# Two-layer transformer: windowed attention, learned memory, linear attention and routed experts

A Trainium2 kernel in Tile, and a series of changes to it. Each change is traced through the code, then its result is given.

The kernel handles 8,192 tokens in 16 groups of 512. The first phase normalises each group, runs windowed attention, and accumulates a gradient for a memory matrix, keeping each group's hidden features in `res`. The second phase applies the updated memory, gates and a feed-forward block, then writes tokens to DRAM and router logits to `lg`. `route` turns the logits into slot tables, `experts` gathers tokens by those tables, and a linear-attention phase followed by a second expert layer finishes the output. Tiles come from tagged pools whose slots rotate, and tracked reads and writes on tiles order the engines and DMAs.

## The inputs

The reference program's inputs, by name, type and shape:

~~~text
L0_attn_x: float32 [8, 1024, 256]
L0_attn_mem_W: float32 [256, 256]
L0_attn_mem_b: float32 [256]
L0_attn_P: float32 [10, 256]
L0_attn_Wi: float32 [256, 256]
L0_attn_bi: float32 [256]
L0_attn_Wl1: float32 [256, 256]
L0_attn_bl1: float32 [256]
L0_attn_Wl2: float32 [256, 256]
L0_attn_bl2: float32 [256]
L0_attn_Wo: float32 [256, 256]
L0_attn_bo: float32 [256]
L0_attn_fgate: float32 [1]
L0_attn_lrate: float32 [1]
L0_attn_Wg: float32 [256, 512]
L0_attn_bg: float32 [256]
L0_attn_W1: float32 [1024, 256]
L0_attn_b1: float32 [1024]
L0_attn_W2: float32 [256, 1024]
L0_attn_b2: float32 [256]
L0_attn_g1: float32 [256]
L0_attn_be1: float32 [256]
L0_attn_g2: float32 [256]
L0_attn_be2: float32 [256]
L0_attn_g3: float32 [256]
L0_attn_be3: float32 [256]
L0_ffn_gate_weight: float32 [8, 256]
L0_ffn_ln_gamma: float32 [256]
L0_ffn_ln_beta: float32 [256]
L0_ffn_wi: float32 [8, 256, 1024]
L0_ffn_wo: float32 [8, 1024, 256]
L0_ffn_conf_w1: float32 [128, 256]
L0_ffn_conf_b1: float32 [128]
L0_ffn_conf_w2: float32 [1, 128]
L0_ffn_conf_b2: float32 [1]
L0_ffn_comp_w: float32 [1, 256]
L0_ffn_comp_b: float32 [1]
L1_attn_W_qkv: float32 [768, 256]
L1_attn_W_out: float32 [256, 256]
L1_attn_b_out: float32 [256]
L1_ffn_wg: float32 [256, 8]
L1_ffn_w1: float32 [8, 256, 1024]
L1_ffn_b1: float32 [8, 1024]
L1_ffn_w2: float32 [8, 1024, 256]
L1_ffn_b2: float32 [8, 256]
~~~

## The kernel

This version passes the check below.

~~~python
from contextlib import ExitStack
import concourse.bass as bass
import concourse.tile as tile
from concourse import mybir
from concourse.masks import make_identity
from concourse._compat import with_exitstack
F32 = mybir.dt.float32
I32 = mybir.dt.int32
AF = mybir.ActivationFunctionType
ALU = mybir.AluOpType
AX = mybir.AxisListType
PSUM = bass.MemoryType.PSUM
DRAM = bass.MemoryType.DRAM
B, S, H = 8, 1024, 256
NTOK = B * S
P = 128
NT = NTOK // P
TG = 4
GT = TG * P
NG = NTOK // GT
GB = S // GT
HC = H // P
FF = 1024
FC = FF // P
WIN = 16
HALO = 32
SLOTS = 10
NE = 8
CAP0 = 2 * NTOK // NE // 4
CAP1 = NTOK // NE
EPS = 1e-5
EPS_ATT = 1e-6
EPS_NORM = 1e-12
NEG = -1e30
COLS = {}
_at = 0
for _n, _w in (("bi", HC), ("bl1", HC), ("bl2", HC), ("mem_b", HC), ("bo", HC), ("bg", HC),
               ("g1", HC), ("be1", HC), ("g2", HC), ("be2", HC), ("b1", FC)):
    COLS[_n] = (_at, _w)
    _at += _w
NCOL = _at
ROWS = ("g2", "be2", "b2", "g3", "be3", "gamma", "beta", "b_out")
def _rows(ap):
    return ap.rearrange("(j p) c -> p j c", p=P)
@with_exitstack
def sandwich_kernel(ctx: ExitStack, tc: tile.TileContext, a, out: bass.AP):
    nc = tc.nc
    const = ctx.enter_context(tc.tile_pool(name="const", bufs=1))
    res = ctx.enter_context(tc.tile_pool(name="res", bufs=NG + 2))
    keep = ctx.enter_context(tc.tile_pool(name="keep", bufs=1))
    small = ctx.enter_context(tc.tile_pool(name="small", bufs=4))
    dram = ctx.enter_context(tc.tile_pool(name="dram", bufs=1, space=DRAM))
    x1T_d = dram.tile([NG * P, HC * GT], F32, name="x1T_d")
    tok_d = dram.tile([NTOK, H], F32, name="tok_d")
    eo0_d = dram.tile([NE * CAP0, H], F32, name="eo0_d")
    xt_d = dram.tile([NTOK, H], F32, name="xt_d")
    eo1_d = dram.tile([NE * CAP1, H], F32, name="eo1_d")
    ident = const.tile([P, P], F32, name="ident")
    make_identity(nc, ident)
    ones = const.tile([P, P], F32, name="ones")
    nc.vector.memset(ones, 1.0)
    tri = const.tile([P, P], F32, name="tri")
    nc.gpsimd.affine_select(out=tri, in_=ones, pattern=[[1, P]], compare_op=ALU.is_gt,
                            fill=0.0, base=0, channel_multiplier=-1)
    mhalf = const.tile([P, TG], F32, name="mhalf")
    nc.vector.memset(mhalf, -0.5)
    mask = const.tile([P, HALO + P], F32, name="mask")
    nc.vector.memset(mask, 0.0)
    nc.gpsimd.affine_select(out=mask, in_=mask, pattern=[[1, HALO + P]], compare_op=ALU.is_ge,
                            fill=NEG, base=-(HALO - WIN), channel_multiplier=-1)
    nc.gpsimd.affine_select(out=mask, in_=mask, pattern=[[-1, HALO + P]], compare_op=ALU.is_ge,
                            fill=NEG, base=HALO, channel_multiplier=1)
    cols = const.tile([P, NCOL], F32, name="cols")
    nc.sync.dma_start(cols, a["cols"])
    rows = const.tile([P, len(ROWS), H], F32, name="rows")
    nc.scalar.dma_start(rows.rearrange("p r c -> p (r c)"),
                        a["rows"].rearrange("r c -> (r c)").partition_broadcast(P))
    scal = const.tile([P, 2], F32, name="scal")
    nc.sync.dma_start(scal, a["scal"].partition_broadcast(P))
    def col(name, i):
        at, _ = COLS[name]
        return cols[:, at + i : at + i + 1]
    def row(name):
        return rows[:, ROWS.index(name), :]
    def row4(name):
        return row(name).unsqueeze(1).to_broadcast([P, TG, H])
    bb = const.tile([P, H], F32, name="bb")
    nc.vector.tensor_add(bb, row("be2"), row("b2"))
    nbg = const.tile([P, HC], F32, name="nbg")
    nc.vector.tensor_scalar(nbg, cols[:, COLS["bg"][0] : COLS["bg"][0] + HC], -1.0, None, ALU.mult)
    desc = const.tile([P, NE], F32, name="desc")
    nc.gpsimd.iota(desc, pattern=[[-1, NE]], base=NE, channel_multiplier=0,
                   allow_small_or_imprecise_dtypes=True)
    iota_p = const.tile([P, P], F32, name="iota_p")
    nc.gpsimd.iota(iota_p, pattern=[[1, P]], base=0, channel_multiplier=0,
                   allow_small_or_imprecise_dtypes=True)
    tokid = const.tile([P, NT], F32, name="tokid")
    nc.gpsimd.iota(tokid, pattern=[[P, NT]], base=1, channel_multiplier=1,
                   allow_small_or_imprecise_dtypes=True)
    run = const.tile([P, NE, NT], F32, name="run")
    nc.vector.memset(run, 1.0)
    nc.vector.memset(run[:, :, 0:1], 0.0)
    lg = keep.tile([P, NT, NE], F32, name="lg")
    mr = keep.tile([P, NT, 2], F32, name="mr")
    def rsqrt(dst, src, n):
        nc.gpsimd.tensor_tensor(dst, src, mhalf[:, :n], ALU.pow)
    def ln_stats(views, tag):
        n = len(views)
        st = small.tile([P, n, 6], F32, tag=f"st{n}", name=f"st_{tag}")
        mv = small.tile([P, n, 2], F32, tag=f"mv_{tag}", name=f"mv_{tag}")
        ve = small.tile([P, n], F32, tag=f"ve{n}", name=f"ve_{tag}")
        rs = small.tile([P, n], F32, tag=f"rs_{tag}", name=f"rs_{tag}")
        for i, v in enumerate(views):
            nc.vector.bn_stats(st[:, i, :], v)
            nc.vector.bn_aggr(mv[:, i, :], st[:, i, :])
        nc.vector.tensor_scalar(ve, mv[:, :, 1], EPS, None, ALU.add)
        rsqrt(rs, ve, n)
        return mv, rs
    def ln_apply(dst, src, mv, rs, i):
        nc.vector.tensor_scalar(dst, src, mv[:, i, 0:1], rs[:, i : i + 1], ALU.subtract, ALU.mult)
    def layernorm(dst, src, tag):
        n = dst.shape[1]
        mv, rs = ln_stats([src[:, i, :] for i in range(n)], tag)
        for i in range(n):
            ln_apply(dst[:, i, :], src[:, i, :], mv, rs, i)
        return mv, rs
    def to_features(ps, src, evac, n=TG):
        for c in range(HC):
            t = ps.tile([P, n * P], F32, tag="tp", name="tp")
            for j in range(n):
                nc.tensor.transpose(t[:, j * P : (j + 1) * P], src[:, j, c * P : (c + 1) * P], ident)
            evac(c, t)
    def linear(ps, w, k_in, n_out, evac, n=GT):
        for o in range(n_out):
            t = ps.tile([P, n], F32, tag="mm", name="mm")
            for k, v in enumerate(k_in):
                nc.tensor.matmul(t, w[:, k, o * P : (o + 1) * P], v, start=(k == 0),
                                 stop=(k == len(k_in) - 1))
            evac(o, t)
    def load_w(pool, name, k, eng=None):
        w = pool.tile([P, k, a[name].shape[-1]], F32, name=f"w_{name}")
        (eng or nc.sync).dma_start(w, a[name].rearrange("(k p) o -> p k o", p=P))
        return w
    hddT = {}
    with ExitStack() as ph:
        wp = ph.enter_context(tc.tile_pool(name="w1", bufs=1))
        wi_ = load_w(wp, "WiT", HC, nc.scalar)
        wl1 = load_w(wp, "Wl1T", HC, nc.scalar)
        wl2 = load_w(wp, "Wl2T", HC, nc.scalar)
        wmem = load_w(keep, "memWT", HC, nc.scalar)
        grad = wp.tile([P, HC, H], F32, name="grad")
        efull = [wp.tile([P, 2 * P], F32, name=f"efull{i}") for i in range(4)]
        for e in efull:
            nc.gpsimd.memset(e[:, 0 : P - HALO], 0.0)
        p1 = ph.enter_context(tc.tile_pool(name="p1", bufs=1))
        p2 = ph.enter_context(tc.tile_pool(name="p2", bufs=2))
        p3 = ph.enter_context(tc.tile_pool(name="p3", bufs=3))
        ps2 = ph.enter_context(tc.tile_pool(name="ps2", bufs=2, space=PSUM))
        psm = ph.enter_context(tc.tile_pool(name="psm", bufs=3, space=PSUM))
        psg = ph.enter_context(tc.tile_pool(name="psg", bufs=1, space=PSUM))
        def memory_chain(src, n, hdst):
            N = n * P
            knT = p1.tile([P, HC, N], F32, tag="knT", name="knT")
            to_features(ps2, src, lambda c, t: nc.vector.tensor_copy(knT[:, c, :], t), n)
            kpT = p2.tile([P, HC, N], F32, tag="kpT", name="kpT")
            linear(psm, wi_, [knT[:, k, :] for k in range(HC)], HC,
                   lambda o, t: nc.scalar.activation(kpT[:, o, :], t, AF.Identity, bias=col("bi", o)), N)
            h1T = p1.tile([P, HC, N], F32, tag="h1T", name="h1T")
            linear(psm, wl1, [kpT[:, k, :] for k in range(HC)], HC,
                   lambda o, t: nc.scalar.activation(h1T[:, o, :], t, AF.Silu, bias=col("bl1", o)), N)
            linear(psm, wl2, [h1T[:, k, :] for k in range(HC)], HC,
                   lambda o, t: nc.scalar.activation(hdst[:, o, :], t, AF.Silu, bias=col("bl2", o)), N)
            dT = p1.tile([P, HC, N], F32, tag="dT", name="dT")
            linear(psm, wmem, [hdst[:, k, :] for k in range(HC)], HC,
                   lambda o, t: nc.vector.scalar_tensor_tensor(dT[:, o, :], t, col("mem_b", o), kpT[:, o, :],
                                                               ALU.add, ALU.subtract), N)
            return dT
        def to_tokens(srcT, n, tag):
            dst = p1.tile([P, n, H], F32, tag=tag, name=tag)
            for j0 in range(0, n, 2):
                m = min(2, n - j0)
                t = ps2.tile([P, m, H], F32, tag="tp", name="tp")
                for j in range(m):
                    for c in range(HC):
                        nc.tensor.transpose(t[:, j, c * P : (c + 1) * P],
                                            srcT[:, c, (j0 + j) * P : (j0 + j + 1) * P], ident)
                nc.scalar.copy(dst[:, j0 : j0 + m, :], t)
            return dst
        def accumulate(dtok, htok, n, k, first):
            g = psg.tile([P, HC, H], F32, tag="g", name="g")
            for j in range(HC):
                for i in range(n):
                    nc.tensor.matmul(g[:, j, :], htok[:k, i, j * P : (j + 1) * P], dtok[:k, i, :],
                                     start=(i == 0), stop=(i == n - 1))
            if first:
                nc.vector.tensor_copy(grad, g)
            else:
                nc.vector.tensor_add(grad, grad, g)
        pt = p1.tile([P, 1, H], F32, tag="pt", name="pt")
        nc.gpsimd.memset(pt, 0.0)
        nc.sync.dma_start(pt[:SLOTS, 0, :], a["P"])
        psq = p1.tile([P, H], F32, tag="psq", name="psq")
        pss = small.tile([P, 1], F32, tag="pss", name="pss")
        nc.scalar.activation(psq, pt[:, 0, :], AF.Square, accum_out=pss)
        psc = small.tile([P, 1], F32, tag="psc", name="psc")
        nc.vector.tensor_scalar(psc, pss, EPS_NORM * EPS_NORM, None, ALU.max)
        prn = small.tile([P, 1], F32, tag="prn", name="prn")
        rsqrt(prn, psc, 1)
        pkn = p1.tile([P, 1, H], F32, tag="pkn", name="pkn")
        nc.vector.tensor_scalar(pkn[:, 0, :], pt[:, 0, :], prn, None, ALU.mult)
        hP = p1.tile([P, HC, P], F32, tag="hP", name="hP")
        dP = memory_chain(pkn, 1, hP)
        dPt = to_tokens(dP, 1, "dtok")
        hPt = to_tokens(hP, 1, "htok")
        dPs = p1.tile([P, 1, H], F32, tag="dPs", name="dPs")
        nc.vector.tensor_scalar(dPs, dPt, float(B), None, ALU.mult)
        accumulate(dPs, hPt, 1, SLOTS, True)
        xn_prev = xnT_prev = None
        for g in range(NG):
            start = g % GB == 0
            xg = p2.tile([P, TG, H], F32, tag="xg", name="xg")
            nc.sync.dma_start(xg, _rows(a["x"][g * GT : (g + 1) * GT, :]))
            xn = p3.tile([P, TG, H], F32, tag="xn", name="xn")
            mv, rs = layernorm(xn, xg, "in")
            xnT = p2.tile([P, HC, HALO + GT], F32, tag="xnT", name="xnT")
            to_features(ps2, xn, lambda c, t: nc.scalar.copy(xnT[:, c, HALO:], t))
            if not start:
                nc.gpsimd.tensor_copy(xnT[:, :, :HALO], xnT_prev[:, :, GT:])
            ss = small.tile([P, TG], F32, tag="ss", name="ss")
            nc.vector.scalar_tensor_tensor(ss, mv[:, :, 1], float(H), rs, ALU.mult, ALU.mult)
            nc.vector.tensor_tensor(ss, ss, rs, ALU.mult)
            nc.vector.tensor_scalar(ss, ss, EPS_NORM * EPS_NORM, None, ALU.max)
            rn = small.tile([P, TG], F32, tag="rn", name="rn")
            rsqrt(rn, ss, TG)
            kn = p1.tile([P, TG, H], F32, tag="kn", name="kn")
            for j in range(TG):
                nc.vector.tensor_scalar(kn[:, j, :], xn[:, j, :], rn[:, j : j + 1], None, ALU.mult)
            hd = res.tile([P, HC, GT], F32, tag="res", name=f"hddT{g}")
            hddT[g] = hd
            dT = memory_chain(kn, TG, hd)
            yn = p2.tile([P, TG, H], F32, tag="yn", name="yn")
            for j in range(TG):
                first = start and j == 0
                off = HALO if first else 0
                q = HALO + j * P
                sp = ps2.tile([P, HALO + P], F32, tag="sc", name="sc")
                for c in range(HC):
                    nc.tensor.matmul(sp[:, off:], xnT[:, c, q : q + P],
                                     xnT[:, c, q - HALO + off : q + P], start=(c == 0), stop=(c == HC - 1))
                sm = p2.tile([P, HALO + P], F32, tag="sm", name="sm")
                nc.vector.scalar_tensor_tensor(sm[:, off:], sp[:, off:], float(H) ** -0.5, mask[:, off:],
                                               ALU.mult, ALU.add)
                nmx = small.tile([P, 1], F32, tag="nmx", name="nmx")
                nc.vector.tensor_reduce(nmx, sm[:, off:], AX.X, ALU.max, negate=True)
                ef = efull[(g * TG + j) % 4]
                den = small.tile([P, 1], F32, tag="den", name="den")
                nc.scalar.activation(ef[:, P - HALO + off :], sm[:, off:], AF.Exp, bias=nmx, accum_out=den)
                rd = small.tile([P, 1], F32, tag="rd", name="rd")
                nc.vector.reciprocal(rd, den)
                lo = 1 if first else 0
                te = ps2.tile([P, 2, P], F32, tag="tp", name="te")
                for h in range(lo, 2):
                    nc.tensor.transpose(te[:, h, :], ef[:, h * P : (h + 1) * P], ident)
                eT = p2.tile([P, 2, P], F32, tag="eT", name="eT")
                nc.vector.tensor_copy(eT[:, lo:, :], te[:, lo:, :])
                av = ps2.tile([P, H], F32, tag="sc", name="av")
                nc.tensor.matmul(av, eT[:, 1, :], xn[:, j, :], start=True, stop=first)
                if not first:
                    kprev = xn[:, j - 1, :] if j else xn_prev[:, TG - 1, :]
                    nc.tensor.matmul(av, eT[:, 0, :], kprev, start=False, stop=True)
                nc.vector.scalar_tensor_tensor(yn[:, j, :], av, rd, xn[:, j, :], ALU.mult, ALU.add)
            layernorm(yn, yn, "at")
            x1T = p2.tile([P, HC, GT], F32, tag="x1T", name="x1T")
            to_features(ps2, yn, lambda c, t: nc.vector.tensor_scalar(
                x1T[:, c, :], t, col("g1", c), col("be1", c), ALU.mult, ALU.add))
            nc.sync.dma_start(x1T_d[g * P : (g + 1) * P, :], x1T.rearrange("p c n -> p (c n)"))
            dtok = to_tokens(dT, TG, "dtok")
            htok = to_tokens(hd, TG, "htok")
            accumulate(dtok, htok, TG, P, False)
            xn_prev, xnT_prev = xn, xnT
        sc2 = small.tile([P, 2], F32, tag="sc2", name="sc2")
        nc.vector.tensor_scalar(sc2[:, 0:1], scal[:, 0:1], -1.0, 1.0, ALU.mult, ALU.add)
        nc.vector.tensor_scalar(sc2[:, 1:2], scal[:, 1:2], 2.0 / (B * (S + SLOTS) * H), None, ALU.mult)
        wnew = keep.tile([P, HC, H], F32, name="wnew")
        nc.vector.tensor_scalar(wnew, wmem, sc2[:, 0:1], None, ALU.mult)
        nc.vector.scalar_tensor_tensor(wnew, grad, sc2[:, 1:2], wnew, ALU.mult, ALU.add)
    xr = {}
    with ExitStack() as ph:
        wp = ph.enter_context(tc.tile_pool(name="w2", bufs=1))
        wo_ = load_w(wp, "WoT", HC, nc.scalar)
        wg_ = load_w(wp, "WgT", 2 * HC, nc.scalar)
        w1_ = load_w(wp, "W1T", HC, nc.scalar)
        w2_ = load_w(wp, "W2T", FC, nc.scalar)
        gw = load_w(wp, "gwT", HC, nc.scalar)
        p1 = ph.enter_context(tc.tile_pool(name="q1", bufs=1))
        p2 = ph.enter_context(tc.tile_pool(name="q2", bufs=2))
        pf = ph.enter_context(tc.tile_pool(name="qf", bufs=FC + 4))
        ps2 = ph.enter_context(tc.tile_pool(name="qs2", bufs=2, space=PSUM))
        psm = ph.enter_context(tc.tile_pool(name="qsm", bufs=3, space=PSUM))
        psl = ph.enter_context(tc.tile_pool(name="qsl", bufs=1, space=PSUM))
        for g in range(NG):
            hd = hddT.pop(g)
            xg = p2.tile([P, TG, H], F32, tag="xg", name="xg")
            nc.sync.dma_start(xg, _rows(a["x"][g * GT : (g + 1) * GT, :]))
            x1T = p2.tile([P, HC, GT], F32, tag="x1T", name="x1T")
            nc.sync.dma_start(x1T.rearrange("p c n -> p (c n)"), x1T_d[g * P : (g + 1) * P, :])
            meT = p1.tile([P, HC, GT], F32, tag="meT", name="meT")
            linear(psm, wnew, [hd[:, k, :] for k in range(HC)], HC,
                   lambda o, t: nc.scalar.activation(meT[:, o, :], t, AF.Identity, bias=col("mem_b", o)))
            moT = p2.tile([P, HC, GT], F32, tag="moT", name="moT")
            linear(psm, wo_, [meT[:, k, :] for k in range(HC)], HC,
                   lambda o, t: nc.scalar.activation(moT[:, o, :], t, AF.Identity, bias=col("bo", o)))
            ga = p1.tile([P, HC, GT], F32, tag="ga", name="ga")
            gn = p1.tile([P, HC, GT], F32, tag="gn", name="gn")
            def gates(o, t):
                nc.scalar.activation(ga[:, o, :], t, AF.Sigmoid, bias=col("bg", o))
                nc.scalar.activation(gn[:, o, :], t, AF.Sigmoid, bias=nbg[:, o : o + 1], scale=-1.0)
            linear(psm, wg_, [x1T[:, k, :] for k in range(HC)] + [moT[:, k, :] for k in range(HC)], HC, gates)
            nc.gpsimd.tensor_tensor(gn, gn, moT, ALU.mult)
            nc.vector.scalar_tensor_tensor(ga, ga, 1.0, x1T, ALU.add, ALU.mult)
            nc.gpsimd.tensor_tensor(ga, ga, gn, ALU.add)
            xh = p2.tile([P, TG, H], F32, tag="xh", name="xh")
            tps = []
            for j0 in range(0, TG, 2):
                t = ps2.tile([P, 2, H], F32, tag="tr", name="tr")
                for j in range(2):
                    for c in range(HC):
                        nc.tensor.transpose(t[:, j, c * P : (c + 1) * P],
                                            ga[:, c, (j0 + j) * P : (j0 + j + 1) * P], ident)
                tps += [t[:, 0, :], t[:, 1, :]]
            mv, rs = ln_stats(tps, "x2")
            for j in range(TG):
                ln_apply(xh[:, j, :], tps[j], mv, rs, j)
            x2T = p1.tile([P, HC, GT], F32, tag="x2T", name="x2T")
            to_features(ps2, xh, lambda c, t: nc.scalar.activation(
                x2T[:, c, :], t, AF.Identity, bias=col("be2", c), scale=col("g2", c)))
            nc.gpsimd.tensor_tensor(xh, xh, row4("g2"), ALU.mult)
            nc.gpsimd.tensor_tensor(xh, xh, bb.unsqueeze(1).to_broadcast([P, TG, H]), ALU.add)
            fT = [pf.tile([P, GT], F32, tag="fT", name="fT") for _ in range(FC)]
            linear(psm, w1_, [x2T[:, k, :] for k in range(HC)], FC,
                   lambda o, t: nc.scalar.activation(fT[o], t, AF.Silu, bias=col("b1", o)))
            for j in range(TG):
                t = psm.tile([P, H], F32, tag="mm", name="ff")
                for f in range(FC):
                    nc.tensor.matmul(t, fT[f][:, j * P : (j + 1) * P], w2_[:, f, :], start=(f == 0),
                                     stop=(f == FC - 1))
                nc.vector.tensor_add(xh[:, j, :], xh[:, j, :], t)
            layernorm(xh, xh, "ff")
            nc.vector.tensor_tensor(xh, xh, row4("g3"), ALU.mult)
            nc.vector.tensor_tensor(xh, xh, row4("be3"), ALU.add)
            layernorm(xh, xh, "l0")
            xa = res.tile([P, TG, H], F32, tag="res", name=f"xa{g}")
            xr[g] = xa
            nc.vector.tensor_tensor(xa, xg, xh, ALU.add)
            tk = p2.tile([P, TG, H], F32, tag="tk", name="tk")
            mv, rs = layernorm(tk, xa, "xm")
            nc.gpsimd.tensor_copy(mr[:, g * TG : (g + 1) * TG, 0], mv[:, :, 0])
            nc.gpsimd.tensor_copy(mr[:, g * TG : (g + 1) * TG, 1], rs)
            layernorm(tk, tk, "tk")
            nc.vector.tensor_tensor(tk, tk, row4("gamma"), ALU.mult)
            nc.vector.tensor_tensor(tk, tk, row4("beta"), ALU.add)
            nc.sync.dma_start(_rows(tok_d[g * GT : (g + 1) * GT, :]), tk)
            tkT = p1.tile([P, HC, GT], F32, tag="tkT", name="tkT")
            to_features(ps2, tk, lambda c, t: nc.scalar.copy(tkT[:, c, :], t))
            router(nc, psl, lg, tkT, gw, g)
    didx0 = keep.tile([P, NE * CAP0 // P], I32, name="didx0")
    gidx = keep.tile([P, NT], I32, name="gidx")
    wt = keep.tile([P, NT], F32, name="wt")
    env = (tc, nc, ones, tri, run, desc, iota_p, tokid)
    route(env, lg, CAP0, didx0, gidx, wt)
    experts(tc, nc, ident, tok_d, didx0, CAP0, a["wi"], a["wo"], AF.Gelu, None, None, eo0_d)
    with ExitStack() as ph:
        wp = ph.enter_context(tc.tile_pool(name="w3", bufs=1))
        wqkv = load_w(wp, "WqkvT", HC)
        wout = load_w(wp, "WoutT", HC)
        wg2 = load_w(wp, "wg", HC)
        p1 = ph.enter_context(tc.tile_pool(name="r1", bufs=1))
        p2 = ph.enter_context(tc.tile_pool(name="r2", bufs=2))
        p3 = ph.enter_context(tc.tile_pool(name="r3", bufs=3))
        pk = ph.enter_context(tc.tile_pool(name="rk", bufs=S // P + 4))
        ps2 = ph.enter_context(tc.tile_pool(name="rs2", bufs=2, space=PSUM))
        psm = ph.enter_context(tc.tile_pool(name="rsm", bufs=3, space=PSUM))
        psk = ph.enter_context(tc.tile_pool(name="rsk", bufs=1, space=PSUM))
        for b in range(B):
            xT = []
            kvs = []
            for gg in range(GB):
                g = b * GB + gg
                xa = xr[g]
                eo = p3.tile([P, TG, H], F32, tag="eo", name="eo")
                for j in range(TG):
                    t = g * TG + j
                    gather(nc, eo[:, j, :], eo0_d, gidx[:, t : t + 1])
                xm = p2.tile([P, TG, H], F32, tag="xm", name="xm")
                for j in range(TG):
                    t = g * TG + j
                    nc.vector.tensor_scalar(xm[:, j, :], xa[:, j, :], mr[:, t, 0:1], mr[:, t, 1:2],
                                            ALU.subtract, ALU.mult)
                    nc.vector.scalar_tensor_tensor(xm[:, j, :], eo[:, j, :], wt[:, t : t + 1], xm[:, j, :],
                                                   ALU.mult, ALU.add)
                layernorm(xm, xm, "mo")
                nc.gpsimd.tensor_tensor(xa, xa, xm, ALU.add)
                layernorm(xm, xa, "la")
                xnT = p3.tile([P, HC, GT], F32, tag="xnT", name="xnT")
                to_features(ps2, xm, lambda c, t: nc.scalar.copy(xnT[:, c, :], t))
                xT.append(xnT)
                for j in range(TG):
                    t = psm.tile([P, 2 * H], F32, tag="mm", name="kv")
                    for c in range(HC):
                        nc.tensor.matmul(t, xnT[:, c, j * P : (j + 1) * P], wqkv[:, c, H:], start=(c == 0),
                                         stop=(c == HC - 1))
                    kv = pk.tile([P, 2 * H], F32, tag="kv", name="kv")
                    nc.vector.tensor_scalar(kv[:, :H], t[:, :H], 0.0, EPS_ATT, ALU.max, ALU.add)
                    nc.scalar.copy(kv[:, H:], t[:, H:])
                    kvs.append(kv)
            n = len(kvs)
            pkv = psk.tile([P, HC, H], F32, tag="pkv", name="pkv")
            pks = psk.tile([P, HC], F32, tag="pks", name="pks")
            for c in range(HC):
                for i, kv in enumerate(kvs):
                    nc.tensor.matmul(pkv[:, c, :], kv[:, H + c * P : H + (c + 1) * P], kv[:, :H],
                                     start=(i == 0), stop=(i == n - 1))
            for c in range(HC):
                for i, kv in enumerate(kvs):
                    nc.tensor.matmul(pks[:, c : c + 1], kv[:, c * P : (c + 1) * P], ones[:, 0:1],
                                     start=(i == 0), stop=(i == n - 1))
            vk = p1.tile([P, HC, H], F32, tag="vk", name="vk")
            nc.vector.tensor_copy(vk, pkv)
            mo = p2.tile([P, HC, H + 1], F32, tag="mo", name="mo")
            for d in range(HC):
                t = psm.tile([P, H], F32, tag="mm", name="mo")
                for c in range(HC):
                    nc.tensor.matmul(t, vk[:, c, d * P : (d + 1) * P], wout[:, c, :], start=(c == 0),
                                     stop=(c == HC - 1))
                nc.scalar.copy(mo[:, d, :H], t)
                nc.vector.tensor_copy(mo[:, d, H : H + 1], pks[:, d : d + 1])
            for gg in range(GB):
                g = b * GB + gg
                xa = xr[g]
                qT = p2.tile([P, HC, GT], F32, tag="qT", name="qT")
                linear(psm, wqkv, [xT[gg][:, k, :] for k in range(HC)], HC,
                       lambda o, t: nc.vector.tensor_scalar(qT[:, o, :], t, 0.0, EPS_ATT, ALU.max, ALU.add))
                at = p2.tile([P, TG, H], F32, tag="at", name="at")
                for j in range(TG):
                    t = psm.tile([P, H + 1], F32, tag="mm", name="at")
                    for d in range(HC):
                        nc.tensor.matmul(t, qT[:, d, j * P : (j + 1) * P], mo[:, d, :], start=(d == 0),
                                         stop=(d == HC - 1))
                    z = small.tile([P, 2], F32, tag="z", name="z")
                    nc.vector.tensor_scalar(z[:, 0:1], t[:, H : H + 1], EPS_ATT, None, ALU.add)
                    nc.vector.reciprocal(z[:, 1:2], z[:, 0:1])
                    nc.vector.scalar_tensor_tensor(at[:, j, :], t[:, :H], z[:, 1:2], row("b_out"),
                                                   ALU.mult, ALU.add)
                layernorm(at, at, "ao")
                nc.gpsimd.tensor_tensor(xa, xa, at, ALU.add)
                layernorm(at, xa, "xt")
                nc.sync.dma_start(_rows(xt_d[g * GT : (g + 1) * GT, :]), at)
                xtT = p2.tile([P, HC, GT], F32, tag="xtT", name="xtT")
                to_features(ps2, at, lambda c, t: nc.scalar.copy(xtT[:, c, :], t))
                router(nc, psk, lg, xtT, wg2, g)
    didx1 = keep.tile([P, NE * CAP1 // P], I32, name="didx1")
    route(env, lg, CAP1, didx1, gidx, wt)
    experts(tc, nc, ident, xt_d, didx1, CAP1, a["w1"], a["w2"], AF.Relu, a["eb1"], a["eb2"], eo1_d)
    with ExitStack() as ph:
        p3 = ph.enter_context(tc.tile_pool(name="s3", bufs=3))
        for g in range(NG):
            xa = xr[g]
            eo = p3.tile([P, TG, H], F32, tag="eo", name="eo")
            for j in range(TG):
                t = g * TG + j
                gather(nc, eo[:, j, :], eo1_d, gidx[:, t : t + 1])
                nc.vector.tensor_scalar(eo[:, j, :], eo[:, j, :], wt[:, t : t + 1], None, ALU.mult)
            layernorm(eo, eo, "fo")
            nc.vector.tensor_tensor(eo, xa, eo, ALU.add)
            nc.sync.dma_start(_rows(out[g * GT : (g + 1) * GT, :]), eo)
def gather(nc, dst, src, idx):
    nc.gpsimd.indirect_dma_start(out=dst, out_offset=None, in_=src,
                                 in_offset=bass.IndirectOffsetOnAxis(ap=idx, axis=0),
                                 bounds_check=src.shape[0] - 1, oob_is_err=False)
def router(nc, ps, lg, xT, w, g):
    t = ps.tile([P, TG, NE], F32, tag="lg", name="lgp")
    for j in range(TG):
        for c in range(HC):
            nc.tensor.matmul(t[:, j, :], xT[:, c, j * P : (j + 1) * P], w[:, c, :], start=(c == 0),
                             stop=(c == HC - 1))
    nc.vector.tensor_copy(lg[:, g * TG : (g + 1) * TG, :], t)
def route(env, lg, cap, didx, gidx, wt):
    tc, nc, ones, tri, run, desc, iota_p, tokid = env
    nb = NE * cap // P
    with ExitStack() as ph:
        p1 = ph.enter_context(tc.tile_pool(name="t1", bufs=1))
        p4 = ph.enter_context(tc.tile_pool(name="t4", bufs=4))
        ps = ph.enter_context(tc.tile_pool(name="ts", bufs=1, space=PSUM))
        full = [P, NT, NE]
        def b3(v):
            return v.unsqueeze(2).to_broadcast(full)
        mx = p1.tile([P, NT], F32, name="mx")
        nc.vector.tensor_reduce(mx, lg, AX.X, ALU.max)
        d = p1.tile(full, F32, name="d")
        nc.vector.tensor_tensor(d, lg, b3(mx), ALU.subtract)
        e = p1.tile(full, F32, name="e")
        nc.scalar.activation(e, d, AF.Exp)
        r = p1.tile([P, NT], F32, name="r")
        nc.vector.tensor_reduce(r, e, AX.X, ALU.add)
        nc.vector.reciprocal(r, r)
        oh = p1.tile(full, F32, name="oh")
        nc.vector.scalar_tensor_tensor(oh, d, 0.0, desc.unsqueeze(1).to_broadcast(full), ALU.is_equal, ALU.mult)
        m2 = p1.tile([P, NT], F32, name="m2")
        nc.vector.tensor_reduce(m2, oh, AX.X, ALU.max)
        nc.vector.tensor_tensor(oh, oh, b3(m2), ALU.is_equal)
        ohf = oh.rearrange("p t e -> p (t e)")
        pin = ps.tile(full, F32, name="pin")
        nc.tensor.matmul(pin.rearrange("p t e -> p (t e)"), tri, ohf, start=True, stop=True)
        ptot = ps.tile(full, F32, name="ptot")
        nc.tensor.matmul(ptot.rearrange("p t e -> p (t e)"), ones, ohf, start=True, stop=True)
        tot = p1.tile([P, NE, NT], F32, name="tot")
        nc.vector.tensor_copy(tot, ptot.rearrange("p t e -> p e t"))
        cs = p1.tile([P, NE, NT], F32, name="cs")
        nc.vector.tensor_tensor_scan(cs.rearrange("p e t -> p (e t)"), run.rearrange("p e t -> p (e t)"),
                                     tot.rearrange("p e t -> p (e t)"), 0.0, ALU.mult, ALU.add)
        nc.vector.tensor_tensor(cs, cs, tot, ALU.subtract)
        pos = p1.tile(full, F32, name="pos")
        nc.vector.tensor_tensor(pos, pin, cs.rearrange("p e t -> p t e"), ALU.add)
        nc.vector.tensor_tensor(pos, pos, oh, ALU.mult)
        rank = p1.tile([P, NT], F32, name="rank")
        nc.vector.tensor_reduce(rank, pos, AX.X, ALU.add)
        kp = p1.tile([P, NT], F32, name="kp")
        nc.vector.tensor_scalar(kp, rank, float(cap), None, ALU.is_lt)
        nc.vector.tensor_tensor(wt, r, kp, ALU.mult)
        eb = p1.tile([P, NT], F32, name="eb")
        nc.vector.tensor_scalar(eb, m2, -float(cap), float(NE * cap), ALU.mult, ALU.add)
        sl = p1.tile([P, NT], F32, name="sl")
        nc.vector.scalar_tensor_tensor(sl, rank, float(cap - 1), eb, ALU.min, ALU.add)
        nc.vector.tensor_copy(gidx, sl)
        far = float(1 << 20)
        nc.vector.tensor_scalar(kp, kp, -far, far, ALU.mult, ALU.add)
        nc.vector.tensor_tensor(sl, rank, eb, ALU.add)
        nc.vector.tensor_tensor(sl, sl, kp, ALU.add)
        si = p1.tile([P, NT], I32, name="si")
        nc.vector.tensor_copy(si, sl)
        lo = p1.tile([P, NT], I32, name="lo")
        nc.vector.tensor_scalar(lo, si, P - 1, None, ALU.bitwise_and)
        hi = p1.tile([P, NT], I32, name="hi")
        nc.vector.tensor_scalar(hi, si, 7, None, ALU.arith_shift_right)
        lof = p1.tile([P, NT], F32, name="lof")
        nc.vector.tensor_copy(lof, lo)
        hif = p1.tile([P, NT], F32, name="hif")
        nc.vector.tensor_copy(hif, hi)
        tab = ps.tile([P, nb], F32, name="tab")
        for t in range(NT):
            one = p4.tile([P, P], F32, tag="one", name="one")
            nc.vector.tensor_scalar(one, iota_p, lof[:, t : t + 1], None, ALU.is_equal)
            val = p4.tile([P, nb], F32, tag="val", name="val")
            nc.vector.tensor_scalar(val, iota_p[:, :nb], hif[:, t : t + 1], tokid[:, t : t + 1],
                                    ALU.is_equal, ALU.mult)
            nc.tensor.matmul(tab, one, val, start=(t == 0), stop=(t == NT - 1))
        tf = p1.tile([P, nb], F32, name="tf")
        nc.vector.tensor_scalar(tf, tab, -1.0, 0.0, ALU.add, ALU.max)
        nc.vector.tensor_copy(didx, tf)
def experts(tc, nc, ident, src, didx, cap, w1, w2, act, b1, b2, dst):
    with ExitStack() as ph:
        p2 = ph.enter_context(tc.tile_pool(name="e2", bufs=2))
        pc = ph.enter_context(tc.tile_pool(name="ec", bufs=1))
        p3 = ph.enter_context(tc.tile_pool(name="e3", bufs=3))
        pf = ph.enter_context(tc.tile_pool(name="ef", bufs=FC + 4))
        pst = ph.enter_context(tc.tile_pool(name="est", bufs=2, space=PSUM))
        psh = ph.enter_context(tc.tile_pool(name="esh", bufs=3, space=PSUM))
        pso = ph.enter_context(tc.tile_pool(name="eso", bufs=3, space=PSUM))
        if b1 is not None:
            b1c = pc.tile([P, NE * FC], F32, name="b1c")
            nc.sync.dma_start(b1c, b1)
        for e in range(NE):
            wa = p2.tile([P, HC, FF], F32, tag="wa", name="wa")
            nc.sync.dma_start(wa, w1[e].rearrange("(k p) f -> p k f", p=P))
            wb = p2.tile([P, FC, H], F32, tag="wb", name="wb")
            nc.scalar.dma_start(wb, w2[e].rearrange("(k p) f -> p k f", p=P))
            if b2 is not None:
                b2r = p2.tile([P, H], F32, tag="b2r", name="b2r")
                nc.sync.dma_start(b2r, b2[e].partition_broadcast(P))
            for q in range(cap // GT):
                s0 = e * cap + q * GT
                d = p3.tile([P, TG, H], F32, tag="d", name="d")
                for j in range(TG):
                    i = s0 // P + j
                    gather(nc, d[:, j, :], src, didx[:, i : i + 1])
                dT = p2.tile([P, HC, GT], F32, tag="dT", name="dT")
                for c in range(HC):
                    t = pst.tile([P, GT], F32, tag="tp", name="tp")
                    for j in range(TG):
                        nc.tensor.transpose(t[:, j * P : (j + 1) * P], d[:, j, c * P : (c + 1) * P], ident)
                    nc.vector.tensor_copy(dT[:, c, :], t)
                hT = []
                for f in range(FC):
                    t = psh.tile([P, GT], F32, tag="h", name="h")
                    for c in range(HC):
                        nc.tensor.matmul(t, wa[:, c, f * P : (f + 1) * P], dT[:, c, :], start=(c == 0),
                                         stop=(c == HC - 1))
                    h = pf.tile([P, GT], F32, tag="hT", name="hT")
                    if b1 is None:
                        nc.scalar.activation(h, t, act)
                    else:
                        nc.scalar.activation(h, t, act, bias=b1c[:, e * FC + f : e * FC + f + 1])
                    hT.append(h)
                o = p2.tile([P, TG, H], F32, tag="o", name="o")
                for j in range(TG):
                    t = pso.tile([P, H], F32, tag="o", name="op")
                    for f in range(FC):
                        nc.tensor.matmul(t, hT[f][:, j * P : (j + 1) * P], wb[:, f, :], start=(f == 0),
                                         stop=(f == FC - 1))
                    if b2 is None:
                        nc.vector.tensor_copy(o[:, j, :], t)
                    else:
                        nc.vector.tensor_add(o[:, j, :], t, b2r)
                nc.sync.dma_start(_rows(dst[s0 : s0 + GT, :]), o)
def _layout(i):
    import numpy as np
    def c(x):
        return np.ascontiguousarray(np.asarray(x))
    A = {k[len("L0_attn_"):]: np.asarray(v) for k, v in i.items() if k.startswith("L0_attn_")}
    F = {k[len("L0_ffn_"):]: np.asarray(v) for k, v in i.items() if k.startswith("L0_ffn_")}
    by_partition = [A[n].reshape(-1, P).T for n in COLS]
    by_row = {"g2": A["g2"], "be2": A["be2"], "b2": A["b2"], "g3": A["g3"], "be3": A["be3"],
              "gamma": F["ln_gamma"], "beta": F["ln_beta"], "b_out": np.asarray(i["L1_attn_b_out"])}
    return {
        "x": c(A["x"].reshape(NTOK, H)),
        "P": c(A["P"]),
        "WiT": c(A["Wi"].T), "Wl1T": c(A["Wl1"].T), "Wl2T": c(A["Wl2"].T), "memWT": c(A["mem_W"].T),
        "WoT": c(A["Wo"].T), "WgT": c(A["Wg"].T), "W1T": c(A["W1"].T), "W2T": c(A["W2"].T),
        "cols": c(np.concatenate(by_partition, axis=1)),
        "rows": c(np.stack([by_row[n] for n in ROWS])),
        "scal": c(np.concatenate([A["fgate"], A["lrate"]])),
        "gwT": c(F["gate_weight"].T), "wi": c(F["wi"]), "wo": c(F["wo"]),
        "WqkvT": c(np.asarray(i["L1_attn_W_qkv"]).T), "WoutT": c(np.asarray(i["L1_attn_W_out"]).T),
        "wg": c(i["L1_ffn_wg"]), "w1": c(i["L1_ffn_w1"]), "w2": c(i["L1_ffn_w2"]),
        "eb1": c(np.asarray(i["L1_ffn_b1"]).reshape(NE * FC, P).T), "eb2": c(i["L1_ffn_b2"]),
    }
def kernel(**inputs):
    import concourse.bacc as _bacc
    from concourse.bass_utils import run_bass_kernel_spmd as _run
    nc = _bacc.Bacc("TRN2", target_bir_lowering=False, num_devices=1)
    arrays, args = {}, {}
    for name, v in _layout(inputs).items():
        arrays[f"in_{name}_dram"] = v
        args[name] = nc.dram_tensor(f"in_{name}_dram", v.shape, mybir.dt.from_np(v.dtype), kind="ExternalInput").ap()
    out = nc.dram_tensor("out_0_dram", (NTOK, H), F32, kind="ExternalOutput").ap()
    with tile.TileContext(nc) as tc:
        sandwich_kernel(tc, args, out)
    r = _run(nc, [arrays], core_ids=[0])
    return r.results[0]["out_0_dram"].reshape(B, S, H)
~~~

## The check

Each version is built for the chip and then run in the instruction-level simulator with its race detector on. The run must end, and the outputs must be finite and agree with the reference within bounds. A version can fail by a data race (a PSUM bank conflict among them), a semaphore race, a deadlock, NaN or inf, wrong values, a read of memory that it has not written, or a refusal by the build. The simulator fills memory that was never written with NaN and refuses most reads of bytes that still belong to an earlier tile. Tile gives a tile its slot at its first write; tiles of one tag take their slots in the order in which the code first writes them, while other ready work may be reordered; a deadlock over slots is found when the kernel is built.

## Change 1, to the kernel above

~~~diff
--- before.py
+++ after.py
@@ -26,7 +26,7 @@
 HALO = 32
 SLOTS = 10
 NE = 8
-CAP0 = 2 * NTOK // NE // 4
+CAP0 = int(2.0 * (4 * 512) / NE)
 CAP1 = NTOK // NE
 EPS = 1e-5
 EPS_ATT = 1e-6
@@ -160,17 +160,17 @@
         psg = ph.enter_context(tc.tile_pool(name="psg", bufs=1, space=PSUM))
         def memory_chain(src, n, hdst):
             N = n * P
-            knT = p1.tile([P, HC, N], F32, tag="knT", name="knT")
+            knT = p2.tile([P, HC, N], F32, tag="knT", name="knT")
             to_features(ps2, src, lambda c, t: nc.vector.tensor_copy(knT[:, c, :], t), n)
             kpT = p2.tile([P, HC, N], F32, tag="kpT", name="kpT")
             linear(psm, wi_, [knT[:, k, :] for k in range(HC)], HC,
                    lambda o, t: nc.scalar.activation(kpT[:, o, :], t, AF.Identity, bias=col("bi", o)), N)
-            h1T = p1.tile([P, HC, N], F32, tag="h1T", name="h1T")
+            h1T = p2.tile([P, HC, N], F32, tag="h1T", name="h1T")
             linear(psm, wl1, [kpT[:, k, :] for k in range(HC)], HC,
                    lambda o, t: nc.scalar.activation(h1T[:, o, :], t, AF.Silu, bias=col("bl1", o)), N)
             linear(psm, wl2, [h1T[:, k, :] for k in range(HC)], HC,
                    lambda o, t: nc.scalar.activation(hdst[:, o, :], t, AF.Silu, bias=col("bl2", o)), N)
-            dT = p1.tile([P, HC, N], F32, tag="dT", name="dT")
+            dT = p2.tile([P, HC, N], F32, tag="dT", name="dT")
             linear(psm, wmem, [hdst[:, k, :] for k in range(HC)], HC,
                    lambda o, t: nc.vector.scalar_tensor_tensor(dT[:, o, :], t, col("mem_b", o), kpT[:, o, :],
                                                                ALU.add, ALU.subtract), N)
@@ -196,23 +196,23 @@
                 nc.vector.tensor_copy(grad, g)
             else:
                 nc.vector.tensor_add(grad, grad, g)
-        pt = p1.tile([P, 1, H], F32, tag="pt", name="pt")
+        pt = p2.tile([P, 1, H], F32, tag="xg", name="pt")
         nc.gpsimd.memset(pt, 0.0)
         nc.sync.dma_start(pt[:SLOTS, 0, :], a["P"])
-        psq = p1.tile([P, H], F32, tag="psq", name="psq")
+        psq = p2.tile([P, H], F32, tag="kn", name="psq")
         pss = small.tile([P, 1], F32, tag="pss", name="pss")
         nc.scalar.activation(psq, pt[:, 0, :], AF.Square, accum_out=pss)
         psc = small.tile([P, 1], F32, tag="psc", name="psc")
         nc.vector.tensor_scalar(psc, pss, EPS_NORM * EPS_NORM, None, ALU.max)
         prn = small.tile([P, 1], F32, tag="prn", name="prn")
         rsqrt(prn, psc, 1)
-        pkn = p1.tile([P, 1, H], F32, tag="pkn", name="pkn")
+        pkn = p2.tile([P, 1, H], F32, tag="yn", name="pkn")
         nc.vector.tensor_scalar(pkn[:, 0, :], pt[:, 0, :], prn, None, ALU.mult)
-        hP = p1.tile([P, HC, P], F32, tag="hP", name="hP")
+        hP = p2.tile([P, HC, P], F32, tag="x1T", name="hP")
         dP = memory_chain(pkn, 1, hP)
         dPt = to_tokens(dP, 1, "dtok")
         hPt = to_tokens(hP, 1, "htok")
-        dPs = p1.tile([P, 1, H], F32, tag="dPs", name="dPs")
+        dPs = p2.tile([P, 1, H], F32, tag="kn", name="dPs")
         nc.vector.tensor_scalar(dPs, dPt, float(B), None, ALU.mult)
         accumulate(dPs, hPt, 1, SLOTS, True)
         xn_prev = xnT_prev = None
@@ -232,7 +232,7 @@
             nc.vector.tensor_scalar(ss, ss, EPS_NORM * EPS_NORM, None, ALU.max)
             rn = small.tile([P, TG], F32, tag="rn", name="rn")
             rsqrt(rn, ss, TG)
-            kn = p1.tile([P, TG, H], F32, tag="kn", name="kn")
+            kn = p2.tile([P, TG, H], F32, tag="kn", name="kn")
             for j in range(TG):
                 nc.vector.tensor_scalar(kn[:, j, :], xn[:, j, :], rn[:, j : j + 1], None, ALU.mult)
             hd = res.tile([P, HC, GT], F32, tag="res", name=f"hddT{g}")
~~~

The change rewrites the `CAP0` expression, moves `knT`, `h1T`, `dT` and `kn` to the two-slot pool `p2`, and puts `pt`, `psq`, `pkn`, `hP` and `dPs` under tags of the group loop. Two things are to be checked: whether the first phase's pools together fit each partition of SBUF, and whether `psq`, `dPs` and `kn` take and release the `kn` slots without a circular wait.

Sizes here are bytes per partition, small tiles padded to 32. `const` holds 14,464, `res` 18 × 4,096 = 73,728, `keep` 7,552, `small` 4 × 1,216 = 4,864 and `w1` 12,288: 112,896 together. `p1` is left with `dtok` and `htok`, 8,192. `p2` has eight tags of 4,096 plus `xnT` 4,352, `sm` 640 and `eT` 1,024, so two slots each cost 77,568. `p3` adds 3 × 4,096 = 12,288. The sum is 210,944, or 206 KiB, inside the roughly 208 KiB that the Trainium skill's page on SBUF gives as usable. `CAP0` evaluates to 512 in both forms.

`psq` is written first under `kn` and `dPs` second, so each finds a free slot. Group 0's `kn` waits for the `AF.Square` activation, the sole access to `psq`. Group 1's waits for the two `accumulate` matmuls that read `dPs`, whose inputs descend from `pt` and `pkn`, never from a loop `kn`. Later groups wait for the eight transposes of two groups earlier. Every wait points backwards in the code, so no circle forms.

Verdict: it passes the check.

Result: the version passed the check.

## Change 2, on top of change 1

~~~diff
--- before.py
+++ after.py
@@ -196,10 +196,10 @@
                 nc.vector.tensor_copy(grad, g)
             else:
                 nc.vector.tensor_add(grad, grad, g)
-        pt = p2.tile([P, 1, H], F32, tag="xg", name="pt")
+        pt = p1.tile([P, 1, H], F32, tag="pt", name="pt")
         nc.gpsimd.memset(pt, 0.0)
         nc.sync.dma_start(pt[:SLOTS, 0, :], a["P"])
-        psq = p2.tile([P, H], F32, tag="kn", name="psq")
+        psq = p1.tile([P, H], F32, tag="psq", name="psq")
         pss = small.tile([P, 1], F32, tag="pss", name="pss")
         nc.scalar.activation(psq, pt[:, 0, :], AF.Square, accum_out=pss)
         psc = small.tile([P, 1], F32, tag="psc", name="psc")
@@ -232,7 +232,7 @@
             nc.vector.tensor_scalar(ss, ss, EPS_NORM * EPS_NORM, None, ALU.max)
             rn = small.tile([P, TG], F32, tag="rn", name="rn")
             rsqrt(rn, ss, TG)
-            kn = p2.tile([P, TG, H], F32, tag="kn", name="kn")
+            kn = p1.tile([P, TG, H], F32, tag="kn", name="kn")
             for j in range(TG):
                 nc.vector.tensor_scalar(kn[:, j, :], xn[:, j, :], rn[:, j : j + 1], None, ALU.mult)
             hd = res.tile([P, HC, GT], F32, tag="res", name=f"hddT{g}")
~~~

The change gives `pt` and `psq` their own tags in `p1` and moves the loop's `kn` from `p2` to `p1`, leaving `dPs` under `kn` in `p2`. Two things are to be checked: whether each group's `kn` is fully read by `memory_chain` before the next group writes its single slot, and whether the slots of `p1` and `p2` fit in SBUF with the other open pools.

Each group's `kn` is filled by four `tensor_scalar` calls and read only inside `memory_chain`, where `to_features` issues HC × TG = 8 transposes of `src`. Those transposes need `tp` slots in PSUM, which `nc.vector.tensor_copy(knT[:, c, :], t)` empties, and `knT` has two slots. All of this stands in the code before the next group's first `kn` write, and none of it reads that next tile. The one slot is therefore released by work that can always proceed, and the next write waits for it.

Per partition, `p1` holds `dtok`, `htok` and `kn` at 4,096 and `pt` and `psq` at 1,024: 14,336. In `p2` the `kn` tag now serves only `dPs`, 1,024, beside seven tags of 4,096 and 6,016 for `xnT`, `sm` and `eT`; two slots make 71,424. `const`, `res`, `keep`, `small` and `w1` take 14,464 + 73,728 + 7,552 + 4,864 + 12,288 = 112,896, and `p3` takes 12,288. The total is 210,944 bytes, 206 KiB, below the roughly 208 KiB stated on the Trainium skill's SBUF page.

Verdict: it passes the check.

Result: the version passed the check.

## Change 3, on top of change 1

~~~diff
--- before.py
+++ after.py
@@ -26,7 +26,7 @@
 HALO = 32
 SLOTS = 10
 NE = 8
-CAP0 = int(2.0 * (4 * 512) / NE)
+CAP0 = 2 * NTOK // NE // 4
 CAP1 = NTOK // NE
 EPS = 1e-5
 EPS_ATT = 1e-6
@@ -160,7 +160,7 @@
         psg = ph.enter_context(tc.tile_pool(name="psg", bufs=1, space=PSUM))
         def memory_chain(src, n, hdst):
             N = n * P
-            knT = p2.tile([P, HC, N], F32, tag="knT", name="knT")
+            knT = p1.tile([P, HC, N], F32, tag="knT", name="knT")
             to_features(ps2, src, lambda c, t: nc.vector.tensor_copy(knT[:, c, :], t), n)
             kpT = p2.tile([P, HC, N], F32, tag="kpT", name="kpT")
             linear(psm, wi_, [knT[:, k, :] for k in range(HC)], HC,
@@ -212,7 +212,7 @@
         dP = memory_chain(pkn, 1, hP)
         dPt = to_tokens(dP, 1, "dtok")
         hPt = to_tokens(hP, 1, "htok")
-        dPs = p2.tile([P, 1, H], F32, tag="kn", name="dPs")
+        dPs = p1.tile([P, 1, H], F32, tag="dPs", name="dPs")
         nc.vector.tensor_scalar(dPs, dPt, float(B), None, ALU.mult)
         accumulate(dPs, hPt, 1, SLOTS, True)
         xn_prev = xnT_prev = None
@@ -232,7 +232,7 @@
             nc.vector.tensor_scalar(ss, ss, EPS_NORM * EPS_NORM, None, ALU.max)
             rn = small.tile([P, TG], F32, tag="rn", name="rn")
             rsqrt(rn, ss, TG)
-            kn = p2.tile([P, TG, H], F32, tag="kn", name="kn")
+            kn = p1.tile([P, TG, H], F32, tag="kn", name="kn")
             for j in range(TG):
                 nc.vector.tensor_scalar(kn[:, j, :], xn[:, j, :], rn[:, j : j + 1], None, ALU.mult)
             hd = res.tile([P, HC, GT], F32, tag="res", name=f"hddT{g}")
~~~

The change restores the earlier `CAP0` expression and returns `knT`, `dPs` and `kn` to the one-slot pool `p1`, while `h1T`, `dT` and the borrowed tags stay in `p2`. Two things are to be checked: whether the single slots of `knT` and `kn` are released before each next group's first write, and whether `CAP0` has the value that `didx0`, `eo0_d` and the group count in `experts` require.

In each group `knT` gets two `tensor_copy` writes and is read by the four matmuls of `linear(psm, wi_, ...)`, which produce `kpT`. `kn` gets four `tensor_scalar` writes and is read by eight transposes. These readers depend on `tp` and `mm` slots of PSUM that the same call's evacuations free, and on no later group's tile. The next group's first write to either slot waits for them, so both single slots hold their data until it is consumed. `dPs` has a tag of its own, read by two matmuls in `accumulate`.

`2 * NTOK // NE // 4` is 16,384 // 8 // 4 = 512. `didx0` then has 8 × 512 / 128 = 32 columns, `eo0_d` has 4,096 rows, and `cap // GT` is one pass per expert, so `i = s0 // P + j` covers 0 to 31. The largest `gidx` is 7 × 512 + 511 = 4,095, the last row.

Against the version it starts from, `p1` grows by 9,216 bytes per partition while `p2` loses 8,192 for `knT` and 6,144 for `kn`, so SBUF use falls by 5,120.

Verdict: it passes the check.

Result: the version passed the check.

## Change 4, to the kernel above

~~~diff
--- before.py
+++ after.py
@@ -206,9 +206,9 @@
         nc.vector.tensor_scalar(psc, pss, EPS_NORM * EPS_NORM, None, ALU.max)
         prn = small.tile([P, 1], F32, tag="prn", name="prn")
         rsqrt(prn, psc, 1)
-        pkn = p1.tile([P, 1, H], F32, tag="pkn", name="pkn")
+        pkn = p2.tile([P, 1, H], F32, tag="yn", name="pkn")
         nc.vector.tensor_scalar(pkn[:, 0, :], pt[:, 0, :], prn, None, ALU.mult)
-        hP = p1.tile([P, HC, P], F32, tag="hP", name="hP")
+        hP = p2.tile([P, HC, P], F32, tag="x1T", name="hP")
         dP = memory_chain(pkn, 1, hP)
         dPt = to_tokens(dP, 1, "dtok")
         hPt = to_tokens(hP, 1, "htok")
~~~

The change moves `pkn` and `hP` from their own tags in `p1` to the `yn` and `x1T` tags of the two-slot pool `p2`. Two things are to be checked: whether `hP` keeps its slot until the `wmem` matmuls and `to_tokens` have read it, and whether the smaller `pkn` and the loop's `yn` tiles share slots with every element read having been written by its own tile.

`hP` is the first tile written under `x1T`, by the two `AF.Silu` activations on `hdst`, which cover all of its 2 × 128 columns. Its readers are the four `wmem` matmuls and the two transposes of `to_tokens(hP, 1, "htok")`. Group 0's `x1T` takes the second slot. Group 1's is the first that needs the slot of `hP`, and its write waits for those six readers, all earlier in the code and independent of any loop `x1T`. `hP` thus keeps its slot until it has been read.

`pkn` is 1,024 bytes per partition in a `yn` slot of 4,096. One `tensor_scalar` writes its 256 columns, and the two transposes read exactly those. Each `yn` is written at `j` = 0 to 3 by `scalar_tensor_tensor` before `layernorm(yn, yn, "at")` reads it, so leftover bytes of `pkn` are never used. Group 1's `yn` waits for the transposes of `pkn`.

`p1` shrinks by 2,048 bytes per partition, and the larger loop tiles already set the slot sizes in `p2`, so the pools still fit.

Verdict: it passes the check.

Result: the version passed the check.

## Change 5, on top of change 2

~~~diff
--- before.py
+++ after.py
@@ -212,7 +212,7 @@
         dP = memory_chain(pkn, 1, hP)
         dPt = to_tokens(dP, 1, "dtok")
         hPt = to_tokens(hP, 1, "htok")
-        dPs = p2.tile([P, 1, H], F32, tag="kn", name="dPs")
+        dPs = p1.tile([P, 1, H], F32, tag="dPs", name="dPs")
         nc.vector.tensor_scalar(dPs, dPt, float(B), None, ALU.mult)
         accumulate(dPs, hPt, 1, SLOTS, True)
         xn_prev = xnT_prev = None
@@ -232,7 +232,7 @@
             nc.vector.tensor_scalar(ss, ss, EPS_NORM * EPS_NORM, None, ALU.max)
             rn = small.tile([P, TG], F32, tag="rn", name="rn")
             rsqrt(rn, ss, TG)
-            kn = p1.tile([P, TG, H], F32, tag="kn", name="kn")
+            kn = p2.tile([P, TG, H], F32, tag="kn", name="kn")
             for j in range(TG):
                 nc.vector.tensor_scalar(kn[:, j, :], xn[:, j, :], rn[:, j : j + 1], None, ALU.mult)
             hd = res.tile([P, HC, GT], F32, tag="res", name=f"hddT{g}")
~~~

The change gives `dPs` its own tag in the one-slot pool `p1` and moves the loop's `kn` to the two-slot pool `p2`. Two things are to be checked: whether `dPs` stays intact in its slot until `accumulate` has read it, and whether the slots of `p1` and `p2`, with the other pools open in the first phase, fit in the SBUF available per partition.

`dPs` is written once, by `nc.vector.tensor_scalar(dPs, dPt, float(B), None, ALU.mult)`, and read by the two matmuls of `accumulate(dPs, hPt, 1, SLOTS, True)`. No other tile in `p1` carries its tag, so its slot has no second tenant and the contents stay intact until they are read.

The sizes decide, in bytes per partition. `const` 14,464, `res` 73,728, `keep` 7,552, `small` 4,864 and `w1` 12,288 make 112,896. `p1` holds `dtok` and `htok` at 4,096 each and `pt`, `psq` and `dPs` at 1,024 each: 11,264. In `p2`, eight tags of 4,096, now with a full-size `kn`, plus `xnT` 4,352, `sm` 640 and `eT` 1,024 make 38,784, or 77,568 for two slots. That is 201,728, or 197 KiB, before `p3`.

`p3` needs three `xn` slots, 12 KiB, for 209 KiB in all. The Trainium skill's SBUF page leaves about 208 KiB of the 224 once the DMA-descriptor scratch is taken. At most 11 KiB remains, so `p3` cannot be placed and the build stops there.

Verdict: the build refuses it.

Result: the version was refused by the build.

~~~text
ValueError: Not enough space for pool "p3" with 12 kb per partition, max_allocated=0 in MemoryType.SB. There was 10.84375 kb per partition left
  Pool allocated at kernel.py:157
  line 647, in kernel: sandwich_kernel(tc, args, out)
~~~
